# A change to a kernel

A Trainium2 kernel in raw Bass. Each change is traced through the code before it is run; then its result is given, and at the end why.

## The inputs

From the reference program:

~~~python
kernel_name = 'mk_seq_preln_d1_jaxref_r4_9e9750'
~~~

The reference program's inputs, by name, type and shape:

~~~text
L0_attn_X: float32 [2, 2048, 256]
L0_attn_Wq: float32 [256, 256]
L0_attn_Wv: float32 [256, 256]
L0_attn_q_norm_w: float32 [16, 16]
L0_attn_v_norm_w: float32 [16, 16]
L0_ffn_Wg: float32 [256, 32]
L0_ffn_W1: float32 [32, 256, 128]
L0_ffn_W2: float32 [32, 128, 256]
L0_ffn_W3: float32 [32, 256, 128]
L0_ffn_Ws1: float32 [256, 256]
L0_ffn_Ws2: float32 [256, 256]
L0_ffn_Ws3: float32 [256, 256]
~~~

## The kernel

This version passes the check below. Parts that the changes do not touch are left out, as marked.

~~~python
from contextlib import ExitStack
import concourse.bass as bass
from concourse import mybir
F32 = mybir.dt.float32
BF16 = mybir.dt.bfloat16
I32 = mybir.dt.int32
U32 = mybir.dt.uint32
ALU = mybir.AluOpType
ACT = mybir.ActivationFunctionType
AX_X = mybir.AxisListType.X
P = 128
LN_EPS = 1e-5
RMS_EPS = 1e-8
TOP_K = 4
CAP_FACTOR = 4
class Tile:
    def __init__(self, t, ring, turn=None):
        self.t, self.ring = t, ring
        self.b = ring % 2
        self.turn = turn
def pipelined(eng, n, unroll, lead, depth, step, before_loop=None):
    def peeled(i):
        def tile_of(skew):
            return Tile(i - skew, (i - skew) % 4, i // unroll) if 0 <= i - skew < n else None
        step(tile_of)
    for i in range(n + depth):
        if i == lead and before_loop is not None:
            before_loop()
        peeled(i)
def wait(eng, sem, count, most=None):
    if isinstance(count, int):
        if count <= 0:
            return
        if most is not None:
            count = min(count, most)
    eng.wait_ge(sem, count)
def wait_at_ends(eng, sem, count, most=None):
    if isinstance(count, int):
        wait(eng, sem, count, most)
def build(nc, X, Wq, Wv, q_norm_w, v_norm_w, Wg, W1, W2, W3, Ws1, Ws2, Ws3, out):
    B, L, D = X.shape
    H, d = q_norm_w.shape
    E = Wg.shape[1]
    F = W1.shape[2]
    FS = Ws1.shape[1]
    T = B * L
    NT = T // P
    NTB = L // P
    KC = D // P
    FC = FS // P
    PAIRS = T * TOP_K
    CAP = CAP_FACTOR * PAIRS // E
    NBE = T // P
    NB = E * NBE
    NJ = PAIRS // P + E
    HG = P // d
    NP_ = H // 2
    TG = 512
    NG = T // TG
    assert D == 256 and d == 16 and F == 128 and FS == 256 and E == 32
    ctx = ExitStack()
    with ctx:
        def sb(name, shape, dt=F32):
            return ctx.enter_context(nc.sbuf_tensor(name, shape, dt))
        def pb(name):
            return ctx.enter_context(nc.psum_tensor(name, [P, 512], F32))
        def sem(name):
            return ctx.enter_context(nc.semaphore(name))
        xn2_rows = nc.dram_tensor("xn2_rows", [T, D], F32).ap()
        lists = nc.dram_tensor("lists", [(NB + 1) * P, 1], F32).ap()
        y_rows = nc.dram_tensor("y_rows", [NJ * P, D], F32).ap()
# ... lines 72 to 79 left out
        ws2 = sb("ws2", [P, FC, D])
        ident = sb("ident", [P, P])
        tri = sb("tri", [P, P])
        keep = sb("keep", [P, NT + 2])
# ... lines 84 to 140 left out
        def part(width):
            cut[0] += width
            assert cut[0] <= E * D
            return arena[:, cut[0] - width:cut[0]]
# ... lines 145 to 150 left out
        xn = part(512).rearrange("p (b c) -> p b c", b=2)
        xnT = part(512).rearrange("p (b g m) -> p b g m", b=2, g=2)
        oT = part(512).rearrange("p (b g l) -> p b g l", b=2, g=2)
        xn2 = part(512).rearrange("p (b c) -> p b c", b=2)
        x2T = part(512).rearrange("p (b g l) -> p b g l", b=2, g=2)
        wqv = part(KC * 512).rearrange("p (k c) -> p k c", k=KC)
        wq_in = s_sb.rearrange("p j g r l -> p (j g r l)")[:, 0:512].rearrange("p (k c) -> p k c", k=2)
        wv_in = s_sb.rearrange("p j g r l -> p (j g r l)")[:, 512:1024].rearrange("p (k c) -> p k c", k=2)
# ... lines 159 to 197 left out
        inside = sb("inside", [P, NT * TOP_K])
        pT0, pT1, pQV, pO = pb("pT0"), pb("pT1"), pb("pQV"), pb("pO")
        pS = [pb(f"pS{j}") for j in range(4)]
        names = """var1_done var2_done ln_done guess_done msq_done gg_done mgg_done fac_done x_first x_rest w_in wc_in wg_in consts_pool consts_dve wt_ps wt_done
            stats1 mean1 rstd1 xn_done xnT_ps xnT_done qv_ps sq_done ss_done rms_done qn_done v_done
            qT_ps qm_done qT_done scores_ps masked state_ps raw_done state_done o_ps oT_done
            ot_ps x2_done stats2 mean2 rstd2 xn2_done x2T_ps x2T_done logits_ps
            lg_done max_done nmx_done exp_done rin_done prob_done top_done ix_done ixf_done oh_done mask_done
            mcum_done rank_ps place_done placed_done pos_done pos_kept pid_done lists_padded
# ... lines 207 to 209 left out
        S = {n: sem(n) for n in names}
# ... lines 211 to 218 left out
        POOL_CONSTS = 27
        def settled(eng, sem, count):
            wait(eng, sem, count)
            if not isinstance(count, int):
                eng.sem_inc(passed[eng.engine], 1)
        block = ctx.enter_context(nc.Block())
        @block.sync
        def _(sp):
# ... lines 227 to 244 left out
            def step(tile_of):
                if (a := tile_of(3)) is not None:
                    wait(sp, S["xn2_done"], a.t + 1)
                    sp.dma_start(xn2_rows.rearrange("(t p) c -> t p c", p=P)[bass.ds(a.t, 1)].rearrange("a p c -> (a p) c"),
                                 xn2[:, a.b, :]).then_inc(stored[a.b], 16)
            pipelined(sp, NT, 2, lead_a, 5, step)
            sp.wait_ge(S["o_ps"], NT)
            sp.wait_ge(S["ot_ps"], NT)
            sp.wait_ge(S["logits_ps"], NT)
            for b in range(2):
                sp.wait_ge(stored[b], 16 * NT // 2)
            sp.dma_start(w2[:], W2.rearrange("e p c -> p e c")).then_inc(S["w2_in"], 16)
            def store_step(tile_of):
                if (a := tile_of(7)) is not None:
                    wait(sp, S["y_done"], a.t + 1)
                    sp.dma_start(y_rows.rearrange("(t p) c -> t p c", p=P)[bass.ds(a.t, 1)].rearrange("a p c -> (a p) c"),
                                 y[:, a.ring, :]).then_inc(put[a.ring], 16)
            pipelined(sp, NJ, 4, lead_b, 8, store_step)
            def out_step(tile_of):
                if (a := tile_of(0)) is not None:
                    wait(sp, S["summed"], a.t + 1)
                    sp.dma_start(out_tiles[bass.ds(a.t, 1)].rearrange("a p c -> (a p) c"),
                                 xall[:, bass.ds(a.t, 1), :].rearrange("p a c -> p (a c)")).then_inc(final[a.b], 16)
# ... lines 268 to 271 left out
        def _(pool):
            def pool_wait(sem, count):
                settled(pool, sem, count)
            pool.memset(pad, float(PAIRS)).then_inc(S["consts_pool"], 1)
            c = [1]
            def chain(ins):
                c[0] += 1
                ins.then_inc(S["consts_pool"], 1)
                pool.wait_ge(S["consts_pool"], c[0])
            chain(pool.memset(ident[:], 0.0))
            chain(pool.affine_select(out=ident[:], in_=ident[:], compare_op=ALU.not_equal, fill=1.0, base=0,
                                     pattern=[[-1, P]], channel_multiplier=1))
            chain(pool.memset(tri[:], 1.0))
# ... lines 285 to 313 left out
            def scatter(a, k):
                pool.indirect_dma_start(out=lists, out_offset=bass.IndirectOffsetOnAxis(ap=posi[:, a.b, k:k + 1], axis=0),
                                        in_=pid[:, a.b, k:k + 1], in_offset=None).then_inc(scattered[a.b], 16)
            def step(tile_of):
                if (a := tile_of(0)) is not None:
                    pool_wait(S["mean1"], a.t + 1)
                    pool_wait(S["xn_done"], a.t - 1)
                    pool.tensor_scalar(var1[:], mv1[:, a.b, 1:2], LN_EPS, None, ALU.add).then_inc(S["var1_done"], 1)
                    pool_wait(S["var1_done"], a.t + 1)
                    pool.tensor_tensor(rs1[:, a.b:a.b + 1], var1[:], minus_half[:], ALU.pow
                                       ).then_inc(S["rstd1"], 1)
                if (a := tile_of(6)) is not None:
                    pool_wait(scattered[a.b], (a.t - a.b) * 32)
                    pool.tensor_copy(pid[:, a.b, :], pair_all[:, bass.ds(a.t, 1), :].rearrange("p a k -> p (a k)")
                                     ).then_inc(S["pid_done"], 1)
                    pool_wait(S["pid_done"], a.t + 1)
                    pool_wait(S["pos_done"], a.t + 1)
                    scatter(a, 0)
                    scatter(a, 1)
                if (a := tile_of(4)) is not None:
                    pool_wait(S["mean2"], a.t + 1)
                    pool_wait(S["xn2_done"], a.t - 1)
                    pool.tensor_scalar(var2[:], mv2[:, a.b, 1:2], LN_EPS, None, ALU.add).then_inc(S["var2_done"], 1)
                    pool_wait(S["var2_done"], a.t + 1)
                    pool.tensor_tensor(rs2[:, a.b:a.b + 1], var2[:], minus_half[:], ALU.pow
                                       ).then_inc(S["rstd2"], 1)
                if (a := tile_of(1)) is not None:
                    pool_wait(S["guess_done"], a.t + 1)
                    pool_wait(S["v_done"], a.t - 1)
                    pool.tensor_scalar(msq[:], ss[:, a.b, :], RMS_EPS, None, ALU.add).then_inc(S["msq_done"], 1)
                    pool.tensor_tensor(gg[:], guess[:], guess[:], ALU.mult).then_inc(S["gg_done"], 1)
                    pool_wait(S["msq_done"], a.t + 1)
                    pool_wait(S["gg_done"], a.t + 1)
                    pool.tensor_tensor(mgg[:], msq[:], gg[:], ALU.mult).then_inc(S["mgg_done"], 1)
                    pool_wait(S["mgg_done"], a.t + 1)
                    pool.tensor_scalar(fac[:], mgg[:], -0.5, 1.5, ALU.mult, ALU.add).then_inc(S["fac_done"], 1)
                    pool_wait(S["fac_done"], a.t + 1)
                    pool.tensor_tensor(rr[:, a.b, :], guess[:], fac[:], ALU.mult).then_inc(S["rms_done"], 1)
                if (a := tile_of(6)) is not None:
                    scatter(a, 2)
                    scatter(a, 3)
                if (a := tile_of(2)) is not None:
                    for j in range(2):
                        pool_wait(S["s_copied"], 2 * a.t + j + 1)
                        v = s_sb[:, j].rearrange("p g r l -> p (g r) l")
                        pool.affine_select(out=v, in_=v, compare_op=ALU.is_ge, fill=0.0, base=0,
                                           pattern=[[0, 4], [1, P]], channel_multiplier=-1).then_inc(S["masked_pool"], 1)
# ... lines 361 to 369 left out
            def expert_step(tile_of):
                if (a := tile_of(1)) is not None:
                    pool_wait(S["xT_ps"], a.t - 3)
                    pool_wait(S["bcopy"], a.t + 1)
                    pool.indirect_dma_start(out=xg[:, a.ring, :], out_offset=None, in_=xn2_rows,
                                            in_offset=bass.IndirectOffsetOnAxis(ap=tok_b[:, a.ring:a.ring + 1], axis=0)
                                            ).then_inc(gathered[a.ring], 16)
# ... lines 377 to 380 left out
            def rows_step(tile_of):
                if (a := tile_of(0)) is not None:
                    pool_wait(S["summed"], a.t - 3)
                    pool_wait(S["rcopy"], a.t + 1)
                    for k in range(TOP_K):
                        pool.indirect_dma_start(out=rows[:, a.ring, k, :], out_offset=None, in_=y_rows,
                                                in_offset=bass.IndirectOffsetOnAxis(ap=row_b[:, a.ring, k:k + 1], axis=0)
                                                ).then_inc(rows_in[a.ring], 16)
            pipelined(pool, NT, 4, 4, 0, rows_step)
        @block.scalar
        def _(act):
            for k in range(KC):
                act.wait_ge(S["wt_ps"], k + 1)
                act.copy(wqv[:, k, :], (pT0, pT1)[k][:]).then_inc(S["wt_done"], 1)
            def copy_scores(a, j):
                wait(act, S["scores_ps"], 4 * a.t + j + 1)
                wait(act, S["o_ps"], a.t)
                act.copy(s_sb[:, j].rearrange("p g r l -> p (g r l)"), pS[j][:]).then_inc(S["s_copied"], 1)
            def step(tile_of):
                if (a := tile_of(5)) is not None:
                    wait(act, S["nmx_done"], a.t + 1)
                    wait(act, S["prob_done"], a.t - 1)
                    act.activation(ex[:, a.b, :], lg[:, a.b, :], ACT.Exp, bias=nmx[:, a.b:a.b + 1], scale=1.0,
                                   accum_out=se[:, a.b:a.b + 1]).then_inc(S["exp_done"], 1)
                if (a := tile_of(1)) is not None:
                    wait(act, S["qv_ps"], a.t + 1)
                    wait(act, S["ss_done"], a.t)
                    act.activation(sq, pQV[:], ACT.Square, scale=float(d) ** -0.5).then_inc(S["sq_done"], 1)
                if (a := tile_of(2)) is not None:
                    wait(act, S["qT_ps"], a.t + 1)
                    wait(act, S["scores_ps"], 4 * a.t)
                    for r in range(2):
                        for g in range(KC):
                            last = act.activation(qm[:, r, g, :], pT1[:, g * P:(g + 1) * P], ACT.Copy,
                                                  scale=mwq[:, r, g:g + 1])
                    last.then_inc(S["qm_done"], 1)
                if (a := tile_of(1)) is not None:
                    wait(act, S["ss_done"], a.t + 1)
                    act.activation(lnm[:], ss[:, a.b, :], ACT.Ln, bias=eps_col[:]).then_inc(S["ln_done"], 1)
                    wait(act, S["ln_done"], a.t + 1)
                    wait(act, S["rms_done"], a.t)
                    act.activation(guess[:], lnm[:], ACT.Exp, scale=-0.5).then_inc(S["guess_done"], 1)
                if (a := tile_of(3)) is not None:
                    wait(act, S["o_ps"], a.t + 1)
                    wait(act, S["ot_ps"], a.t - 1)
                    for g in range(KC):
                        last = act.activation(oT[:, a.b, g, :], pO[:, g * P:(g + 1) * P], ACT.Copy, scale=wvc[:, g:g + 1])
                    last.then_inc(S["oT_done"], 1)
                if (a := tile_of(2)) is not None:
                    wait(act, S["o_ps"], a.t)
                    act.copy(qT, pT1[:, 0:D].rearrange("p (g m) -> p g m", g=KC)).then_inc(S["qT_done"], 1)
                if (a := tile_of(4)) is not None:
                    wait(act, S["x2T_ps"], a.t + 1)
                    wait(act, S["logits_ps"], a.t - 1)
                    src = pT0[:, 0:D].rearrange("p (g m) -> p g m", g=KC)
                    act.copy(x2T[:, a.b], src)
                    act.copy(x2T_all[:].rearrange("p k (t l) -> p k t l", l=P)[:, :, bass.ds(a.t, 1), :].rearrange("p k a l -> p k (a l)"),
                             src).then_inc(S["x2T_done"], 1)
                if (a := tile_of(2)) is not None:
                    copy_scores(a, 0)
                if (a := tile_of(0)) is not None:
                    wait(act, S["xnT_ps"], a.t + 1)
                    wait(act, S["qv_ps"], a.t - 1)
                    wait(act, S["scores_ps"], 4 * (a.t - 1))
                    act.copy(xnT[:, a.b], pT0[:, 0:D].rearrange("p (g m) -> p g m", g=KC)).then_inc(S["xnT_done"], 1)
                if (a := tile_of(2)) is not None:
                    copy_scores(a, 1)
                if (a := tile_of(5)) is not None:
                    wait(act, S["rank_ps"], a.t + 1)
                    wait(act, S["placed_done"], a.t)
                    act.copy(rk[:], pT1[:, 0:E]).then_inc(S["rk_done"], 1)
                if (a := tile_of(4)) is not None:
                    wait(act, S["logits_ps"], a.t + 1)
                    wait(act, S["nmx_done"], a.t - 1)
                    wait(act, S["exp_done"], a.t - 1)
                    act.copy(lg[:, a.b, :], pO[:, 0:E]).then_inc(S["lg_done"], 1)
            act.wait_ge(S["wc_in"], 64)
            act.wait_ge(S["consts_pool"], POOL_CONSTS)
            act.wait_ge(S["consts_dve"], 8)
            act.preload_act_table_set("natural_log_exp_and_others")
            pipelined(act, NT, 2, lead_a, 6, step)
            act.preload_act_table(ACT.Silu)
            def expert_step(tile_of):
                if (a := tile_of(4)) is not None:
                    wait(act, S["xT_ps"], a.t + 1)
                    wait(act, S["hb_ps"], a.t - 1)
                    act.copy(xgT[:, a.b], pT0[:, 0:D].rearrange("p (g m) -> p g m", g=KC)).then_inc(S["xT_done"], 1)
                if (a := tile_of(5)) is not None:
                    wait(act, S["hb_ps"], a.t + 1)
                    wait(act, S["ge_done"], a.t - 1)
                    act.activation(sge[:, a.b, :], pS[a.b][:, 0:F], ACT.Silu).then_inc(S["sge_done"], 1)
                if (a := tile_of(7)) is not None:
                    wait(act, S["y_ps"], a.t + 1)
                    wait(act, put[a.ring], (a.t - a.ring) * 4)
                    act.copy(y[:, a.ring, :], pS[2 + a.b][:, 0:D]).then_inc(S["y_done"], 1)
            pipelined(act, NJ, 4, lead_b, 8, expert_step)
            for b in range(4):
                act.wait_ge(put[b], 16 * NJ // 4)
            def shared_step(tile_of):
                if (a := tile_of(0)) is not None:
                    for m in range(FC):
                        wait(act, S["h_ps"], FC * a.t + m + 1)
                        wait(act, S["gsh_done"], FC * (a.t - 1) + m + 1)
                        act.activation(sg[:, m, :], pS[2 * m][:], ACT.Silu).then_inc(S["silu_done"], 1)
            pipelined(act, NG, 2, 2, 1, shared_step)
        @block.tensor
        def _(pe):
            pe.wait_ge(S["w_in"], 32)
            pe.wait_ge(S["consts_pool"], POOL_CONSTS)
            for k in range(KC):
                for n, w in enumerate((wq_in, wv_in)):
                    for o in range(KC):
                        at = n * D + o * P
                        last = pe.transpose((pT0, pT1)[k][:, at:at + P], w[:, o, k * P:(k + 1) * P], ident[:])
                last.then_inc(S["wt_ps"], 1)
            pe.wait_ge(S["wt_done"], KC)
            pe.wait_ge(S["consts_dve"], 5)
            pe.wait_ge(S["wg_in"], 16)
            def step(tile_of):
                if (a := tile_of(1)) is not None:
                    wait(pe, S["xnT_done"], a.t + 1)
                    wait(pe, S["v_done"], a.t)
                    for k in range(KC):
                        last = pe.matmul(pQV[:], xnT[:, a.b, k, :], wqv[:, k, :], start=(k == 0), stop=(k == KC - 1))
                    last.then_inc(S["qv_ps"], 1)
                if (a := tile_of(4)) is not None:
                    wait(pe, S["oT_done"], a.t + 1)
                    wait(pe, S["masked"], 2 * a.t + 4, 2 * NT)
                    wait_at_ends(pe, S["x2_done"], a.t)
                    for g in range(KC):
                        last = pe.transpose(pS[3][:, g * P:(g + 1) * P], oT[:, a.b, g, :], ident[:])
                    last.then_inc(S["ot_ps"], 1)
                if (a := tile_of(2)) is not None:
                    wait(pe, S["qn_done"], a.t + 1)
                    wait(pe, S["rk_done"], a.t - 3)
                    wait(pe, S["qT_done"], a.t)
                    for g in range(KC):
                        last = pe.transpose(pT1[:, g * P:(g + 1) * P], qn[:, a.b, g * P:(g + 1) * P], ident[:])
                    last.then_inc(S["qT_ps"], 1)
                if (a := tile_of(3)) is not None:
                    wait(pe, S["qT_done"], a.t + 1)
                    wait(pe, S["state_done"], a.t)
                    wait(pe, S["lg_done"], a.t - 1)
                    wait_at_ends(pe, S["oT_done"], a.t)
                    wait(pe, S["masked"], 2 * a.t + 2)
                    wait(pe, S["masked_pool"], 2 * a.t + 2)
                    for g in range(KC):
                        pe.matmul(pO[:, g * P:(g + 1) * P], w_bd[:, a.b, g * P:(g + 1) * P], qT[:, g, :],
                                  start=(g == 0), stop=False, skip_group_check=True)
                    for g in range(KC):
                        for r in range(2):
                            for j in range(4):
                                last = pe.matmul(pO[32 * j:32 * j + 32, g * P:(g + 1) * P],
                                                 vp[:, a.b, 4 * g + j, r:r + 2, :], s_sb[:, j, g, r, :],
                                                 start=False, stop=(r == 1), skip_group_check=True)
                    last.then_inc(S["o_ps"], 1)
                if (a := tile_of(2)) is not None:
                    wait(pe, S["v_done"], a.t + 1)
                    wait_at_ends(pe, S["raw_done"], a.t)
                    wait_at_ends(pe, S["x2T_done"], a.t - 2)
                    for g in range(KC):
                        last = pe.matmul(pT0[:, g * P:(g + 1) * P], xn[:, a.b, g * P:(g + 1) * P],
                                         vp[:, a.b, 4 * g:4 * g + 4, 0:3:2, :], start=True, stop=True)
                    last.then_inc(S["state_ps"], 1)
                    wait(pe, S["qm_done"], a.t + 1)
                    wait(pe, S["x2_done"], a.t - 1)
                    wait_at_ends(pe, S["masked"], 2 * a.t)
                    wait_at_ends(pe, S["s_copied"], 2 * a.t)
                for g, j in ((g, j) for g in range(KC) for j in range(4)):
                    if (a := tile_of(2)) is not None:
                        last = pe.matmul(pS[j][:, g * 256:(g + 1) * 256], xnT[32 * j:32 * j + 32, a.b, g, :],
                                         qm[32 * j:32 * j + 32, :, g, :], start=(g == 0), stop=True,
                                         skip_group_check=True)
                        if g == KC - 1:
                            last.then_inc(S["scores_ps"], 1)
                    if (g, j) == (KC - 1, 1) and (a := tile_of(4)) is not None:
                        wait(pe, S["xn2_done"], a.t + 1)
                        wait(pe, S["raw_done"], a.t + 3, NT)
                        wait_at_ends(pe, S["x2T_done"], a.t)
                        for c in range(KC):
                            last = pe.transpose(pT0[:, c * P:(c + 1) * P], xn2[:, a.b, c * P:(c + 1) * P], ident[:])
                        last.then_inc(S["x2T_ps"], 1)
                if (a := tile_of(5)) is not None:
                    wait(pe, S["mask_done"], a.t + 1)
                    wait(pe, S["mcum_done"], a.t)
                    wait(pe, S["qT_done"], a.t + 4, NT)
                    wait_at_ends(pe, S["rk_done"], a.t)
                    pe.matmul(pT1[:, 0:E], tri_bf[:], mask[:, a.b, :], start=True, stop=False)
                    pe.matmul(pT1[:, 0:E], ones_bf[:], mcum[:, a.b, :], start=False, stop=True).then_inc(S["rank_ps"], 1)
                if (a := tile_of(0)) is not None:
                    wait(pe, S["xn_done"], a.t + 1)
                    wait(pe, S["x2T_done"], a.t - 3)
                    wait_at_ends(pe, S["raw_done"], a.t - 1)
                    for g in range(KC):
                        last = pe.transpose(pT0[:, g * P:(g + 1) * P], xn[:, a.b, g * P:(g + 1) * P], ident[:])
                    last.then_inc(S["xnT_ps"], 1)
                if (a := tile_of(4)) is not None:
                    wait(pe, S["x2T_done"], a.t + 1)
                    wait(pe, S["oT_done"], a.t + 2, NT)
                    wait_at_ends(pe, S["lg_done"], a.t)
                    for k in range(KC):
                        last = pe.matmul(pO[:, 0:E], x2T[:, a.b, k, :], wg[:, k, :], start=(k == 0), stop=(k == KC - 1))
                    last.then_inc(S["logits_ps"], 1)
            pipelined(pe, NT, 2, lead_a, 6, step)
            pe.wait_ge(S["mcum_done"], NT)
            pe.wait_ge(S["rk_done"], NT)
            pe.matmul(pT1[:, 0:E], ones_bf[:], mcum[:, NT % 2, :], start=True, stop=True).then_inc(S["cnt_ps"], 1)
            pe.wait_ge(S["tab_blk"], 1)
            for n in range(2):
                last = pe.matmul(pT1[0:1, n * P:(n + 1) * P], ejc[:, n:n + 1], ident[:], start=True, stop=True)
            last.then_inc(S["erow_ps"], 1)
            pe.wait_ge(S["tab_lj_in"], 32)
            pe.transpose(pT0[:, 0:P], lj[:, 0, :], ident[:])
            pe.transpose(pT0[:, P:NJ], lj[0:NJ - P, 1, :], ident[0:NJ - P, 0:NJ - P]).then_inc(S["tab_ps"], 1)
            pe.wait_ge(S["tab_done"], 1)
            pe.wait_ge(S["erow_done"], 1)
            pe.wait_ge(S["w13_in"], 16 * 2 * KC)
            pe.wait_ge(S["w2_in"], 16)
            pe.wait_ge(S["masked"], 2 * NT)
            number = [pe.alloc_register(f"expert{n}") for n in range(4)]
            def load_number(a):
                pe.reg_load(number[a.ring], erow[0:1, bass.ds(a.t, 1)])
            def expert_of(a):
                return nc.s_assert_within(pe.snap(number[a.ring]), 0, E - 1, skip_runtime_bounds_check_because="the table holds experts 0 .. E-1 only")
            def expert_step(tile_of):
                if (a := tile_of(4)) is not None:
                    wait(pe, gathered[a.ring], (a.t - a.ring) * 4 + 16)
                    wait(pe, S["xT_done"], a.t)
                    for g in range(KC):
                        last = pe.transpose(pT0[:, g * P:(g + 1) * P], xg[:, a.ring, g * P:(g + 1) * P], ident[:])
                    last.then_inc(S["xT_ps"], 1)
                if (a := tile_of(5)) is not None:
                    e = expert_of(a)
                    wait(pe, S["xT_done"], a.t + 1)
                    wait(pe, S["ge_done"], a.t - 1)
                    for k in range(KC):
                        last = pe.matmul(pS[a.b][:, 0:2 * F], xgT[:, a.b, k, :],
                                         w13[:, bass.ds(e, 1), k, :, :].rearrange("p a n f -> p (a n f)"),
                                         start=(k == 0), stop=(k == KC - 1))
                    last.then_inc(S["hb_ps"], 1)
                if (a := tile_of(4)) is not None:
                    load_number(a)
                if (a := tile_of(6)) is not None:
                    wait(pe, S["ge_done"], a.t + 1)
                    wait(pe, S["gT_done"], a.t)
                    pe.transpose(pT1[:, 0:P], ge[:, a.b, :], ident[:]).then_inc(S["gT_ps"], 1)
                if (a := tile_of(7)) is not None:
                    e = expert_of(a)
                    wait(pe, S["gT_done"], a.t + 1)
                    wait(pe, S["y_done"], a.t - 1)
                    pe.matmul(pS[2 + a.b][:, 0:D], geT[:, a.b, :],
                              w2[:, bass.ds(e, 1), :].rearrange("p a c -> p (a c)"), start=True, stop=True
                              ).then_inc(S["y_ps"], 1)
            pipelined(pe, NJ, 4, lead_b, 8, expert_step)
            pe.wait_ge(S["y_done"], NJ)
            pe.wait_ge(S["ws_in"], 48)
            def shared_step(tile_of):
                if (a := tile_of(0)) is not None:
                    for m in range(FC):
                        wait(pe, S["gsh_done"], FC * (a.t - 1) + m + 1)
                        for n in range(2):
                            for k in range(KC):
                                last = pe.matmul(pS[2 * m + n][:], ws13[:, k, n, m * P:(m + 1) * P],
                                                 x2T_all[:, k, bass.ds(a.t * TG, TG)], start=(k == 0), stop=(k == KC - 1))
                        last.then_inc(S["h_ps"], 1)
                if (a := tile_of(1)) is not None:
                    wait(pe, S["gsh_done"], FC * (a.t + 1))
                    for q in range(TG // P):
                        wait(pe, S["z_done"], 4 * a.t + q - 1)
                        for m in range(FC):
                            last = pe.matmul((pQV, pO)[q % 2][:, 0:D], gsh[:, a.b, m, q * P:(q + 1) * P], ws2[:, m, :],
                                             start=(m == 0), stop=(m == FC - 1))
                        last.then_inc(S["z_ps"], 1)
            pipelined(pe, NG, 2, 4, 1, shared_step)
        @block.vector
        def _(dve):
            dve.wait_ge(S["consts_pool"], POOL_CONSTS)
            dve.wait_ge(S["wc_in"], 64)
            c = [0]
            def chain(ins):
                c[0] += 1
                ins.then_inc(S["consts_dve"], 1)
                dve.wait_ge(S["consts_dve"], c[0])
            chain(dve.tensor_scalar(par_i[:], par_i[:], 4, 1, ALU.logical_shift_right, ALU.bitwise_and))
            chain(dve.tensor_copy(par_f[:, 1:2], par_i[:]))
            chain(dve.tensor_scalar(par_f[:, 0:1], par_f[:, 1:2], -1.0, 1.0, ALU.mult, ALU.add))
            chain(dve.tensor_copy(eidx[:], eidx_i[:]))
            chain(dve.tensor_copy(pair_all[:].rearrange("p t k -> p (t k)"), pair_i[:]))
            chain(dve.tensor_scalar(ebase[:], eidx[:, 0:E], float(T), None, ALU.mult))
            for r in range(2):
                chain(dve.tensor_scalar(mwq[:, r, :], wqc[:], par_f[:, r:r + 1], None, ALU.mult))
            for g in range(KC):
                chain(dve.tensor_scalar(head_mask[:, g, :], head_mask[:, g, :], wqc[:, g:g + 1], None, ALU.mult))
            chain(dve.tensor_copy(jc[:], jc_i[:]))
            def x_tile(a):
                return xall[:, bass.ds(a.t, 1), :].rearrange("p a c -> p (a c)")
            def step(tile_of):
                a0, a1, a2, a4, a5, a6 = (tile_of(s) for s in (0, 1, 2, 4, 5, 6))
                if a0 is not None:
                    dve.bn_stats(st[:], x_tile(a0)).then_inc(S["stats1"], 1)
                if a6 is not None:
                    wait(dve, S["rk_done"], a6.t + 1)
                    dve.tensor_tensor(place[:], rk[:], ebase[:], ALU.add).then_inc(S["placed_done"], 1)
                if a5 is not None:
                    settled(dve, S["lg_done"], a5.t + 1)
                    dve.max(m8[:], lg[:, a5.b, :]).then_inc(S["max_done"], 1)
                if a0 is not None:
                    settled(dve, S["stats1"], a0.t + 1)
                    dve.bn_aggr(mv1[:, a0.b, :], st[:]).then_inc(S["mean1"], 1)
                if a6 is not None:
                    wait(dve, S["placed_done"], a6.t + 1)
                    dve.tensor_tensor(ohr[:], oh[:], place[:].unsqueeze(1).to_broadcast([P, TOP_K, E]), ALU.mult
                                      ).then_inc(S["place_done"], 1)
                if a5 is not None:
                    wait(dve, S["max_done"], a5.t + 1)
                    wait(dve, S["exp_done"], a5.t - 1)
                    dve.tensor_scalar(nmx[:, a5.b:a5.b + 1], m8[:, 0:1], -1.0, None, ALU.mult).then_inc(S["nmx_done"], 1)
                if a6 is not None:
                    wait(dve, S["place_done"], a6.t + 1)
                    dve.tensor_reduce(pos[:], ohr[:], AX_X, ALU.add).then_inc(S["pos_kept"], 1)
                if a6 is not None:
                    wait(dve, S["pos_kept"], a6.t + 1)
                    wait(dve, scattered[a6.b], (a6.t - a6.b) * 32)
                    dve.tensor_copy(posi[:, a6.b, :], pos[:]).then_inc(S["pos_done"], 1)
                    dve.tensor_copy(posi_all[:, bass.ds(a6.t, 1), :].rearrange("p a k -> p (a k)"), pos[:])
                if a5 is not None:
                    t1 = a5.t + 1
                    wait(dve, S["exp_done"], t1)
                    dve.reciprocal(rin[:], se[:, a5.b:a5.b + 1]).then_inc(S["rin_done"], 1)
                if a4 is not None:
                    wait(dve, S["ot_ps"], a4.t + 1)
                    dve.tensor_tensor(x_tile(a4), x_tile(a4), pS[3][:, 0:D], ALU.add).then_inc(S["x2_done"], 1)
                if a5 is not None:
                    wait(dve, S["rin_done"], t1)
                    dve.tensor_scalar(prob[:], ex[:, a5.b, :], rin[:], None, ALU.mult).then_inc(S["prob_done"], 1)
                if a4 is not None:
                    settled(dve, S["x2_done"], a4.t + 1)
                    dve.bn_stats(st2[:], x_tile(a4)).then_inc(S["stats2"], 1)
                if a1 is not None:
                    wait(dve, S["sq_done"], a1.t + 1)
                    wait(dve, S["rms_done"], a1.t - 1)
                    dve.tensor_reduce(ss[:, a1.b, :], sq.rearrange("p (h e) -> p h e", e=d), AX_X, ALU.add
                                      ).then_inc(S["ss_done"], 1)
                if a5 is not None:
                    settled(dve, S["prob_done"], t1)
                    dve.max(t8[:], prob[:]).then_inc(S["top_done"], 1)
                if a4 is not None:
                    settled(dve, S["stats2"], a4.t + 1)
                    dve.bn_aggr(mv2[:, a4.b, :], st2[:]).then_inc(S["mean2"], 1)
                if a5 is not None:
                    settled(dve, S["top_done"], t1)
                    dve.max_index(ix[:], t8[:], prob[:]).then_inc(S["ix_done"], 1)
                    dve.tensor_copy(wts[:, bass.ds(a5.t, 1), :].rearrange("p a k -> p (a k)"), t8[:, 0:TOP_K])
                if a5 is not None:
                    wait(dve, S["ix_done"], t1)
                    dve.tensor_copy(ixf[:], ix[:, 0:TOP_K]).then_inc(S["ixf_done"], 1)
                if a2 is not None:
                    wait(dve, S["state_ps"], a2.t + 1)
                    dve.scalar_tensor_tensor(out=w_raw[:], in0=w_raw[:], scalar=keep[:, bass.ds(a2.t, 1)], in1=pT0[:, 0:D],
                                             op0=ALU.mult, op1=ALU.add).then_inc(S["raw_done"], 1)
                if a5 is not None:
                    wait(dve, S["ixf_done"], t1)
                    dve.tensor_tensor(oh[:], eidx[:, 0:E].unsqueeze(1).to_broadcast([P, TOP_K, E]),
                                      ixf[:].unsqueeze(2).to_broadcast([P, TOP_K, E]), ALU.is_equal).then_inc(S["oh_done"], 1)
                if a2 is not None:
                    wait(dve, S["raw_done"], a2.t + 1)
                    wait(dve, S["o_ps"], a2.t)
                    dve.scalar_tensor_tensor(out=w_bd[:, 1 - a2.b, :], in0=w_raw[:], scalar=keep[:, bass.ds(a2.t + 1, 1)],
                                             in1=head_mask[:].rearrange("p g c -> p (g c)"), op0=ALU.mult, op1=ALU.mult
                                             ).then_inc(S["state_done"], 1)
                if a5 is not None:
                    wait(dve, S["oh_done"], t1)
                    with nc.allow_low_precision("0 and 1 are exact"):
                        dve.tensor_reduce(mask[:, a5.b, :], oh[:].rearrange("p k e -> p e k"), AX_X, ALU.add
                                          ).then_inc(S["mask_done"], 1)
                if a0 is not None:
                    wait(dve, S["rstd1"], a0.t + 1)
                    wait(dve, S["state_ps"], a0.t - 1)
                    dve.tensor_scalar(xn[:, a0.b, :], x_tile(a0), mv1[:, a0.b, 0:1], rs1[:, a0.b:a0.b + 1],
                                      ALU.subtract, ALU.mult).then_inc(S["xn_done"], 1)
                if a4 is not None:
                    wait(dve, S["rstd2"], a4.t + 1)
                    wait(dve, S["x2T_ps"], a4.t - 1)
                    wait(dve, stored[a4.b], (a4.t - a4.b) * 8)
                    dve.tensor_scalar(xn2[:, a4.b, :], x_tile(a4), mv2[:, a4.b, 0:1], rs2[:, a4.b:a4.b + 1],
                                      ALU.subtract, ALU.mult).then_inc(S["xn2_done"], 1)
                if a5 is not None:
                    wait(dve, S["mask_done"], t1)
                    wait(dve, S["rank_ps"], a5.t)
                    dve.tensor_tensor(mcum[:, 1 - a5.b, :], mcum[:, a5.b, :], mask[:, a5.b, :], ALU.add
                                      ).then_inc(S["mcum_done"], 1)
                if a1 is not None:
                    wait(dve, S["rms_done"], a1.t + 1)
                    wait(dve, S["qT_ps"], a1.t - 1)
                    dve.tensor_tensor(qn[:, a1.b, :].rearrange("p (h e) -> p h e", e=d), pQV[:, 0:D].rearrange("p (h e) -> p h e", e=d),
                                      rr[:, a1.b, 0:H].unsqueeze(2).to_broadcast([P, H, d]), ALU.mult).then_inc(S["qn_done"], 1)
                    wait(dve, S["o_ps"], a1.t - 1)
                    dve.tensor_tensor(vp[:, a1.b, :, 0:3:2, :], pQV[:, D:2 * D].rearrange("p (n r e) -> p n r e", r=2, e=d),
                                      rr[:, a1.b, H:2 * H].rearrange("p (n r) -> p n r", r=2).unsqueeze(3).to_broadcast([P, NP_, 2, d]),
                                      ALU.mult).then_inc(S["v_done"], 1)
                if a2 is not None:
                    for j in (2, 3):
                        wait(dve, S["scores_ps"], 4 * a2.t + j + 1)
                        wait(dve, S["o_ps"], a2.t)
                        dve.tensor_tensor(s_sb[:, j].rearrange("p g r l -> p (g r) l"), pS[j][:].rearrange("p (n l) -> p n l", l=P),
                                          tri[:].unsqueeze(1).to_broadcast([P, 4, P]), ALU.mult).then_inc(S["masked"], 1)
            dve.wait_ge(S["x_first"], 16)
            pipelined(dve, NT, 2, lead_a, 6, step, lambda: dve.wait_ge(S["x_rest"], 16))
            r = [0]
            def tab(ins):
                r[0] += 1
                ins.then_inc(S["tabs"], 1)
                dve.wait_ge(S["tabs"], r[0])
            dve.wait_ge(S["cnt_ps"], 1)
            tab(dve.tensor_scalar(cnt_i[:], pT1[:, 0:E], float(P - 1), None, ALU.add))
            tab(dve.tensor_scalar(nt_i[:], cnt_i[:], 7, None, ALU.logical_shift_right))
            tab(dve.tensor_copy(ntf[:], nt_i[:]))
            tab(dve.tensor_tensor_scan(endt[:], ones_f[:], ntf[:], 0.0, ALU.mult, ALU.add))
            for n in range(2):
                tab(dve.tensor_scalar(behind[:, n, :], endt[:], jc[:, n:n + 1], None, ALU.is_le))
            tab(dve.tensor_reduce(ej[:], behind[:], AX_X, ALU.add))
            tab(dve.tensor_tensor(bnt[:], behind[:], ntf[:].unsqueeze(1).to_broadcast([P, 2, E]), ALU.mult))
            tab(dve.tensor_reduce(stj[:], bnt[:], AX_X, ALU.add))
            tab(dve.tensor_tensor(jrel[:], jc[:], stj[:], ALU.subtract))
            tab(dve.scalar_tensor_tensor(out=blk[:], in0=ej[:], scalar=float(NBE), in1=jrel[:], op0=ALU.mult, op1=ALU.add))
            tab(dve.tensor_scalar(blk_i[:], blk[:], float(NB), None, ALU.min))
            tab(dve.tensor_scalar(ejc[:], ej[:], float(E - 1), None, ALU.min))
            dve.tensor_copy(jrel[:], jc[:]).then_inc(S["tab_blk"], 1)
            flat_w = wts[:].rearrange("p t k -> p (t k)")
            tab(dve.tensor_scalar(rank_i[:], posi_all[:].rearrange("p t k -> p (t k)"), T - 1, None, ALU.bitwise_and))
            tab(dve.tensor_scalar(inside[:], rank_i[:], float(CAP), None, ALU.is_lt))
            tab(dve.tensor_tensor(flat_w, flat_w, inside[:], ALU.mult))
            tab(dve.memset(shift[:], 0.0))
            tab(dve.tensor_tensor(shift[:, 0:E], endt[:], ntf[:], ALU.subtract))
            tab(dve.scalar_tensor_tensor(out=shift[:, 0:E], in0=shift[:, 0:E], scalar=float(P), in1=ebase[:], op0=ALU.mult,
                                         op1=ALU.subtract))
            flat_pos = posi_all[:].rearrange("p t k -> p (t k)")
            tab(dve.tensor_scalar(place_e[:], flat_pos, T.bit_length() - 1, None, ALU.logical_shift_right))
            tab(dve.tensor_copy(place_ef[:], place_e[:]))
            tab(dve.tensor_copy(rowf[:], flat_pos))
            dve.wait_ge(S["erow_ps"], 1)
            dve.tensor_copy(erow[:], pT1[0:1, 0:256]).then_inc(S["erow_done"], 1)
            dve.wait_ge(S["tab_ps"], 1)
            tab(dve.tensor_copy(slot_i[:], pT0[:, 0:NJ]))
            tab(dve.tensor_scalar(tok_i[:], slot_i[:], 2, None, ALU.logical_shift_right))
            tab(dve.tensor_scalar(tok_i[:], tok_i[:], float(T - 1), None, ALU.min))
            dve.engine_nop().then_inc(S["tab_done"], 1)
            def expert_step(tile_of):
# ... lines 829 to 832 left out
                if (a := tile_of(0)) is not None and a.ring == 2:
                    wait(dve, S["moved_done"], a.turn + 1)
                    dve.tensor_tensor(rowf[:], rowf[:], moved[:], ALU.add).then_inc(S["row_tab"], 1)
                if (a := tile_of(0)) is not None:
                    wait(dve, gathered[a.ring], (a.t - a.ring) * 4)
                    dve.tensor_copy(tok_b[:, a.ring:a.ring + 1], tok_i[:, bass.ds(a.t, 1)]).then_inc(S["bcopy"], 1)
                if (a := tile_of(6)) is not None:
                    wait(dve, S["gT_ps"], a.t + 1)
                    wait(dve, S["y_ps"], a.t - 1)
                    dve.tensor_copy(geT[:, a.b, :], pT1[:, 0:P]).then_inc(S["gT_done"], 1)
                if (a := tile_of(5)) is not None:
                    wait(dve, S["sge_done"], a.t + 1)
                    wait(dve, S["gT_ps"], a.t - 1)
                    dve.tensor_tensor(ge[:, a.b, :], sge[:, a.b, :], pS[a.b][:, F:2 * F], ALU.mult).then_inc(S["ge_done"], 1)
            pipelined(dve, NJ, 4, lead_b, 8, expert_step)
            tab(dve.tensor_copy(row_i[:].rearrange("p t k -> p (t k)"), rowf[:]))
            QT_ = TG // P
            for t in range(QT_):
                dve.tensor_copy(row_b[:, t, :], row_i[:, t, :]).then_inc(S["rcopy"], 1)
            def group_step(tile_of):
                if (a := tile_of(0)) is not None:
                    for m in range(FC):
                        wait(dve, S["silu_done"], FC * a.t + m + 1)
                        wait(dve, S["z_ps"], QT_ * (a.t - 1))
                        dve.tensor_tensor(gsh[:, a.b, m, :], sg[:, m, :], pS[2 * m + 1][:], ALU.mult).then_inc(S["gsh_done"], 1)
                if (a := tile_of(1)) is not None:
                    for q in range(QT_):
                        t = a.t * QT_ + q
                        xt = xall[:, bass.ds(t, 1), :].rearrange("p a c -> p (a c)")
                        wait(dve, S["z_ps"], t + 1)
                        dve.tensor_tensor(xt, xt, (pQV, pO)[q % 2][:, 0:D], ALU.add).then_inc(S["z_done"], 1)
                        wait(dve, S["z_done"], t + 1)
                        wait(dve, rows_in[q], 16 * TOP_K * (a.t + 1))
                        for k in range(TOP_K):
                            ins = dve.scalar_tensor_tensor(out=xt, in0=rows[:, q, k, :],
                                                           scalar=wts[:, bass.ds(t, 1), k:k + 1].rearrange("p a k -> p (a k)"),
                                                           in1=xt, op0=ALU.mult, op1=ALU.add)
                            if k < TOP_K - 1:
                                ins.then_inc(S["added"], 1)
# ... lines 872 to 878 left out
_INS = ["L0_attn_X", "L0_attn_Wq", "L0_attn_Wv", "L0_attn_q_norm_w", "L0_attn_v_norm_w", "L0_ffn_Wg", "L0_ffn_W1",
        "L0_ffn_W2", "L0_ffn_W3", "L0_ffn_Ws1", "L0_ffn_Ws2", "L0_ffn_Ws3"]
def kernel(**inputs):
# ... lines 882 to 884 left out
    from concourse.bass_utils import run_bass_kernel_spmd as _run
    nc = _bacc.Bacc("TRN2", target_bir_lowering=False, num_devices=1)
    arrays, args = {}, []
    for name in _INS:
        a = _np.ascontiguousarray(inputs[name])
        arrays[f"in_{name}"] = a
        args.append(nc.dram_tensor(f"in_{name}", a.shape, _mybir.dt.from_np(a.dtype), kind="ExternalInput").ap())
    shape = inputs["L0_attn_X"].shape
    args.append(nc.dram_tensor("out", shape, _mybir.dt.float32, kind="ExternalOutput").ap())
# ... lines 894 to 897 left out
~~~

## The check

Each version is built for the chip and then run in the instruction-level simulator with its race detector on. The run must end, and the outputs must be finite and agree with the reference within bounds. A version can fail by a data race, a semaphore race, a deadlock, NaN or inf, wrong values, a read of memory that it has not written, or a refusal by the build. The simulator fills memory that was never written with NaN and refuses most reads of bytes that still belong to an earlier tile.

## Change 1, to the kernel above

~~~diff
--- before.py
+++ after.py
@@ -497,19 +497,20 @@
             pe.wait_ge(S["consts_dve"], 5)
             pe.wait_ge(S["wg_in"], 16)
             def step(tile_of):
-                if (a := tile_of(1)) is not None:
-                    wait(pe, S["xnT_done"], a.t + 1)
-                    wait(pe, S["v_done"], a.t)
-                    for k in range(KC):
-                        last = pe.matmul(pQV[:], xnT[:, a.b, k, :], wqv[:, k, :], start=(k == 0), stop=(k == KC - 1))
-                    last.then_inc(S["qv_ps"], 1)
-                if (a := tile_of(4)) is not None:
-                    wait(pe, S["oT_done"], a.t + 1)
-                    wait(pe, S["masked"], 2 * a.t + 4, 2 * NT)
-                    wait_at_ends(pe, S["x2_done"], a.t)
+                a1, a4 = tile_of(1), tile_of(4)
+                if a1 is not None:
+                    wait(pe, S["xnT_done"], a1.t + 1)
+                    wait(pe, S["v_done"], a1.t)
+                    pe.matmul(pQV[:], xnT[:, a1.b, 0, :], wqv[:, 0, :], start=True, stop=False)
+                if a4 is not None:
+                    wait(pe, S["oT_done"], a4.t + 1)
+                    wait(pe, S["masked"], 2 * a4.t + 4, 2 * NT)
+                    wait_at_ends(pe, S["x2_done"], a4.t)
                     for g in range(KC):
-                        last = pe.transpose(pS[3][:, g * P:(g + 1) * P], oT[:, a.b, g, :], ident[:])
+                        last = pe.transpose(pS[3][:, g * P:(g + 1) * P], oT[:, a4.b, g, :], ident[:])
                     last.then_inc(S["ot_ps"], 1)
+                if a1 is not None:
+                    pe.matmul(pQV[:], xnT[:, a1.b, 1, :], wqv[:, 1, :], start=False, stop=True).then_inc(S["qv_ps"], 1)
                 if (a := tile_of(2)) is not None:
                     wait(pe, S["qn_done"], a.t + 1)
                     wait(pe, S["rk_done"], a.t - 3)
~~~

### Trace

1. The diff has one hunk, in the tensor engine's `step` of the first phase.
   - `a1, a4 = tile_of(1), tile_of(4)` replaces two walrus bindings.
   - The `for k in range(KC)` pair of matmuls into `pQV` is cut in two. The k=0 matmul stays in place with `start=True, stop=False`. The k=1 matmul, `start=False, stop=True`, which carries `qv_ps`, moves below the oT transposes.
   - The `a4` block (waits on `oT_done`, `masked`, `x2_done`; two transposes into `pS[3]`; `ot_ps`) now stands between the halves, with only its names altered.
   - Buffers and semaphores touched: `xnT`, `wqv`, `oT`, banks `pQV` and `pS[3]`, and `qv_ps`, `ot_ps`. No wait is removed.

2. Names and indices. `assert D == 256` gives KC = 2, so slices 0 and 1 cover the old loop, and the flags equal `start=(k == 0)` and `stop=(k == KC - 1)`. Does a later line use an `a` that the removed walrus used to bind? The next use is `if (a := tile_of(2)) is not None`, which rebinds it, and every later block binds its own. `last` is set inside the `a4` block before its `then_inc`. Both guards on `a1` test the same object, so the halves always come together: `qv_ps` still rises once per tile, NT in all.

3. Accumulation state. Does the work between the halves damage the open group in `pQV`? The Trainium skill, on PSUM, says that a `first_mm` matmul clears bits over its own 2 KiB bank and the quadrants written, and only that bank. `pb` makes each tensor [P, 512] fp32, one full bank, so `pQV` and `pS[3]` are different banks. The transposes clear bits in `pS[3]` only. The k=1 matmul, without the start flag, finds the bits of `pQV` set by k=0 over all 512 columns and 128 partitions, and adds. No other tensor instruction of the step falls between the halves. There is also no second open group in the bank for a group check to object to.

4. The stationary operand. Between the halves the array holds other weights (`oT` data or `ident`). The k=1 call names its own `xnT[:, a1.b, 1, :]`, as the k=0 call names its own, so it does not rely on weights left behind. Operands and memories are those of the old calls.

5. Can a reader see `pQV` half summed? Readers are the scalar engine's Square (`wait(act, S["qv_ps"], a.t + 1)`) and the vector engine's two products for `qn` and `vp`. The products wait `rms_done`, which follows `guess_done`, `ln_done`, `ss_done`, `sq_done`, and so `qv_ps`. `qv_ps` is attached to the k=1 matmul, and the Trainium skill's TensorE page says matmuls start and end in program order. For tile 3, Square waits for `qv_ps` 4, raised only by that tile's second half. The sum is complete when read.

6. Can the k=0 write meet readers of the previous tile? It stands behind `wait(pe, S["v_done"], a1.t)`. For tile 3 that is v_done 3, the product of tile 2, the last read of `pQV`; Square of tile 2 lies earlier in the same chain. A bank collision on `pQV` is thereby excluded for both halves.

7. Does the later k=1 read of `xnT` meet a refill? The scalar engine writes slot `a.b` for tile t after `wait(act, S["qv_ps"], a.t - 1)`, which is the full pair of tile t-2, and after `scores_ps` 4(t-1). For tile 5 in slot 1: qv_ps 4 means tile 3 has finished both halves. The write of `xnT` that feeds both halves is covered by `xnT_done` a1.t + 1, ahead of k=0. The slot is held long enough.

8. Bank `pS[3]`. Earlier readers of the scores are released by `wait(pe, S["masked"], 2 * a4.t + 4, 2 * NT)`, and the previous x2 reading by `x2_done` a4.t. Both waits still stand directly ahead of the transposes. The next scores into `pS[3]` still wait `x2_done` later in the step. That bank's protocol is unaltered.

9. The main question: `qv_ps` for tile i-1 now rises only after the waits for tile i-4. Does any of those waits need that very increment? Take trip i=10: a1.t=9, a4.t=6.
   - `oT_done` 7: the scalar engine does oT of tile 6 in its trip 9. Ahead of it in that trip are Exp of tile 4, Square of tile 8 (qv_ps 9, tensor trip 9), qm of tile 7 (qT_ps 8, trip 9), and Ln/Exp of tile 8. oT itself needs o_ps 7 (trip 9) and ot_ps 5. None needs qv_ps 10.
   - `masked` 16: tiles up to 7, written at the end of vector trip 9. That trip needs ot_ps 6 (tile 5, tensor trip 9), sq_done and rms_done 9, state_ps 8 for tile 7 (trip 9), scores_ps 32 (trip 9), and o_ps 8 at most through `wait(dve, S["o_ps"], a1.t - 1)`, there 7 (tile 6, trip 9). None is of trip 10.
   - `x2_done` 6: tile 5 in vector trip 9, behind ot_ps 6.

10. The chain through the Pool queue for the same trip. rms of tile 8 is in Pool trip 9, after pos_done of tile 3 and mean2 of tile 5. pos_done comes early in vector trip 9; mean2 needs x2 of tile 5, hence ot_ps 6, from tensor trip 9. The vector queue places `bn_aggr(mv2...)` before its own wait for rms_done 9, so Pool gets there first. In tensor trip 9 itself, ot of tile 5 now precedes the second half for tile 8, and its waits by the same count reach only trip 8 of the other engines. The induction goes down to the first trips.

11. First trips and last. At i=1..3 `a4` is None, so the halves are adjacent. At i=4: a1.t=3, a4.t=0; oT_done 1 and masked 4 (tiles 0 and 1) come from scalar and vector trips 3, which need at most qv_ps 3 (tile 2). At i=NT: a1.t=NT-1, a4.t=NT-4, masked 2NT-4, again a trip earlier. At i=NT+1..NT+3 only `a4` exists, with the cap 2*NT. No wait meets itself.

12. Did anything take ot_ps as proof that the qv matmul had finished? x2 reads `pS[3]` only, and the oT refill concerns `oT`. The `w2` load over the arena holding `wqv` and `xnT` waits `logits_ps` NT, raised at i=NT+3, after the last k=1 at i=NT in queue order. Nothing leaned on the old order. The omitted lines of the first phase's allocations do not bear on it.

13. Weighing: no fault came up. The riskiest place is the withheld `qv_ps` behind `masked` 2*a4.t+4. It closes because `for j in (2, 3)` of tile i-3 belongs to vector trip i-1, which asks only for qv of tile i-2. The open group is safe because the intervening writes go to `pS[3]`, another bank. Forecast: the version should pass, at a small cost in latency.

Verdict before the run: it passes the check (chance of passing: 95 in 100).

### Result

The version passed the check. It also gave the right result on a Trainium2 chip.

## Why change 1 passed

A near version failed with a data race:

~~~text
PsumBankConflict: PSUM bank conflict (core 0): PE WRITE(pT1) and the earlier Activation READ(pT1) both use PSUM bank 1, partitions 0-31, and nothing orders them: the earlier instruction is Activation instruction #28 and engine PE is only synchronized with Activation instructions through #27.
Prior Instruction I-3204 : ACT TensorCopy wait:S[o_ps]>=1 out=[dt.float32@w2_set+3584:[[8192, 128], [1, 256]]] in=[dt.float32@pT1_set:[[512, 128], [1, 256]]]  update:S[qT_done]++1
[cut]
~~~

From that version to this one:

~~~diff
--- before.py
+++ after.py
@@ -498,16 +498,18 @@
             pe.wait_ge(S["wg_in"], 16)
             def step(tile_of):
-                if (a := tile_of(4)) is not None:
-                    wait(pe, S["oT_done"], a.t + 1)
-                    wait(pe, S["x2_done"], a.t)
+                a1, a4 = tile_of(1), tile_of(4)
+                if a1 is not None:
+                    wait(pe, S["xnT_done"], a1.t + 1)
+                    wait(pe, S["v_done"], a1.t)
+                    pe.matmul(pQV[:], xnT[:, a1.b, 0, :], wqv[:, 0, :], start=True, stop=False)
+                if a4 is not None:
+                    wait(pe, S["oT_done"], a4.t + 1)
+                    wait(pe, S["masked"], 2 * a4.t + 4, 2 * NT)
+                    wait_at_ends(pe, S["x2_done"], a4.t)
                     for g in range(KC):
-                        last = pe.transpose(pT1[:, D + g * P:D + (g + 1) * P], oT[:, a.b, g, :], ident[:])
+                        last = pe.transpose(pS[3][:, g * P:(g + 1) * P], oT[:, a4.b, g, :], ident[:])
                     last.then_inc(S["ot_ps"], 1)
-                if (a := tile_of(1)) is not None:
-                    wait(pe, S["xnT_done"], a.t + 1)
-                    wait(pe, S["v_done"], a.t)
-                    for k in range(KC):
-                        last = pe.matmul(pQV[:], xnT[:, a.b, k, :], wqv[:, k, :], start=(k == 0), stop=(k == KC - 1))
-                    last.then_inc(S["qv_ps"], 1)
+                if a1 is not None:
+                    pe.matmul(pQV[:], xnT[:, a1.b, 1, :], wqv[:, 1, :], start=False, stop=True).then_inc(S["qv_ps"], 1)
                 if (a := tile_of(2)) is not None:
                     wait(pe, S["qn_done"], a.t + 1)
@@ -709,5 +711,5 @@
                 if a4 is not None:
                     wait(dve, S["ot_ps"], a4.t + 1)
-                    dve.tensor_tensor(x_tile(a4), x_tile(a4), pT1[:, D:2 * D], ALU.add).then_inc(S["x2_done"], 1)
+                    dve.tensor_tensor(x_tile(a4), x_tile(a4), pS[3][:, 0:D], ALU.add).then_inc(S["x2_done"], 1)
                 if a5 is not None:
                     wait(dve, S["rin_done"], t1)
~~~

Two places could have broken: the open sum in `pQV`, and the wait chain now ahead of `qv_ps`. Between the halves only transposes into `pS[3]` are issued. `pb` gives each tensor a whole bank, and by the Trainium skill's PSUM page a first matmul clears bits only in its own bank, so the `stop=True` matmul still adds. `qv_ps` sits on that second half, so Square never reads half a sum. At trip 10 the inserted waits are met by trip 9 of the other engines, so no cycle forms.

The inserted transposes also need a free bank. `wait(pe, S["masked"], 2 * a4.t + 4, 2 * NT)` covers the vector engine's read of `pS[3]` for tile `a4.t + 1`, its last scores reader. The near version wrote those transposes to `pT1[:, D + g * P:D + (g + 1) * P]` behind only `oT_done` and `x2_done`. The scalar step copies oT before qT, so `oT_done` 1 leaves the next qT copy, tile 1 (`wait:S[o_ps]>=1`), unordered. The message names that read against a write of `pT1`. The writing instruction is cut, but it must be the tile 0 transposes, since the tensor engine's next writes of `pT1`, the tile 2 qn transposes, wait for `qT_done` 2. Disjoint columns do not help: the message and the PSUM page both judge by bank and partitions. The move to `pS[3]` with the `masked` wait removes this conflict. The chip run was also right.

The trace in hindsight. The outcome and its reasons agree. Steps 3, 8 and 9 decided it: separate banks; `masked` 2*6+4 = 16, meaning tiles up to 7 are masked; and `oT_done` 7 from scalar trip 9, behind `qv_ps` 9 and not 10. Recounted: `scores_ps` 4*7+3+1 = 32, `x2_done` 6 for tile 5, and 2(NT-4)+4 = 2NT-4 at i=NT. Step 12 relied on `w2` sharing the arena, whose allocation is left out; the near message's `w2_set+3584` address for the qT output supports it. The pass settles the deadlock and bank doubts for this run, and the chip run gives the right result separately.

To carry over. When work is placed between the halves of an open PSUM sum, check that it writes another bank (or only other columns or quadrants of that bank, without clearing the sum's bits or closing its group), that the done increment stays on the last half, and that its waits never need that increment. When a write moves to another PSUM bank, list that bank's readers on every engine and find the wait that covers the latest one.
